# A change to a kernel

A Trainium2 kernel in raw Bass. Each change is traced through the code before it is run; then its result is given, and at the end why.

## The inputs

The reference program's inputs, by name, type and shape:

~~~text
x: float32 [16, 100, 256]
ctx_1024: float32 [16, 361, 256]
L0_xattn_Wq: float32 [256, 256]
L0_xattn_bq: float32 [256]
L0_xattn_Wk: float32 [256, 256]
L0_xattn_bk: float32 [256]
L0_xattn_Wv: float32 [256, 256]
L0_xattn_bv: float32 [256]
L0_xattn_Wo: float32 [256, 256]
L0_xattn_bo: float32 [256]
L0_ffn_gate_w: float32 [32, 256]
L0_ffn_gate_bias: float32 [32]
L0_ffn_w_gate: float32 [32, 128, 256]
L0_ffn_w_up: float32 [32, 128, 256]
L0_ffn_w_down: float32 [32, 256, 128]
L0_ffn_sh_gate: float32 [256, 256]
L0_ffn_sh_up: float32 [256, 256]
L0_ffn_sh_down: float32 [256, 256]
~~~

## The kernel

This version passes the check below. Parts that the changes do not touch are left out, as marked.

~~~python
import math
from contextlib import ExitStack
import concourse.bass as bass
from concourse import mybir
ALU = mybir.AluOpType
ACT = mybir.ActivationFunctionType
AX = mybir.AxisListType
F32 = mybir.dt.float32
F32R = mybir.dt.float32r
BF16 = mybir.dt.bfloat16
I32 = mybir.dt.int32
U32 = mybir.dt.uint32
P = 128
D = 256
KC = D // P
NB = 16
S = 100
NG = 4
BG = NB // NG
TG = BG * S
T = NB * S
NH = 16
DH = D // NH
RG = 4
NE = 32
NX = NE + 2
FI = 128
# ... lines 28 to 31 left out
EPS = 1e-5
ROUTE_SCALE = 2.5
CST = P + TG + BG
MASKED = -1e30
# ... lines 36 to 41 stand in the diff
CAP = T + P
DUMMY = NE * CAP
SINK = T
TILES = 132
RING = 12
# ... lines 47 to 52 stand in the diff
NP = NB // 2
def block_kernel(nc, x, ctx_t, w_attn, w_gate_t, col_bias, row_bias, gate_bias, w_exp, consts, out_t):
    slots = nc.dram_tensor("slots", (DUMMY + P, ROW), F32).ap()
    sums = [nc.dram_tensor(f"sums{i}", (SINK + P, D), F32).ap() for i in range(NSUM)]
    with ExitStack() as top:
        sem = lambda name: top.enter_context(nc.semaphore(name))
        ps = top.enter_context(nc.psum_tensor("ps", [P, 8, 512], F32))
        used = [0]
        def tile(stack, name, shape, dt=F32):
            used[0] += -(-math.prod(shape[1:]) * (2 if dt is BF16 else 4) // 32) * 32
            return stack.enter_context(nc.sbuf_tensor(name, shape, dt))
        keep = lambda name, shape, dt=F32: tile(top, name, shape, dt)
        x_all = keep("x_all", [S, NB, D])
        h_all = keep("h_all", [P, KC, T])
# ... lines 67 to 70 left out
        ident = cst[:, 0:128]
        mask_f = cst[:, 128:128 + TG]
        minus_half = cst[0:S, 528:532]
# ... lines 74 to 77 left out
        ebase = keep("ebase", [S, 2, NE])
# ... lines 79 to 81 left out
        rt = keep("rt", [S, 6, 2 * NE])
# ... lines 83 to 90 left out
        run = keep("run", [S, NE], BF16)
# ... lines 92 to 98 left out
        tab = keep("tab", [1, 2, TILES], I32)
# ... lines 100 to 116 stand in the diff
        part = ExitStack()
        before = used[0]
        tmp = lambda name, shape, dt=F32: tile(part, name, shape, dt)
# ... lines 120 to 130 stand in the diff
        nm = tmp("nm", [S, NH])
# ... lines 132 to 137 stand in the diff
        nmr2 = tmp("nmr2", [S, 4])
        part.close()
        room = used[0] - before
        before = used[0]
# ... lines 142 to 145 left out
        ats = keep("ats", [P, 2, P])
# ... lines 147 to 161 stand in the diff
        part.close()
        fin = top.enter_context(nc.sbuf_tensor("fin", [S, NG, NSUM, BG, D], F32))
# ... lines 164 to 180 stand in the diff
        proj_psum = sem("proj_psum"); x1_ready = sem("x1_ready")
        st2_done = sem("st2_done"); mv2_done = sem("mv2_done"); var2_ready = sem("var2_ready"); shift_ready = sem("shift_ready")
        rstd2_ready = sem("rstd2_ready"); id_ready = sem("id_ready"); h1_ready = sem("h1_ready")
        ht_psum = sem("ht_psum"); ht_ready = sem("ht_ready")
        logit_psum = sem("logit_psum"); tanh_ready = sem("tanh_ready"); step = sem("routing_step")
        mask_ready = sem("mask_ready"); weights_ready = sem("weights_ready"); pos_psum = sem("pos_psum"); pos_ready = sem("pos_ready"); dest_ready = sem("dest_ready")
        run_ready = sem("run_ready")
# ... lines 188 to 192 left out
        expert_in = sem("expert_in")
# ... lines 194 to 203 left out
        group_cols = lambda g: slice(g * TG, (g + 1) * TG)
        batch_cols = lambda B: slice(B * S, (B + 1) * S)
        of_group = lambda ap, g: ap[0:T, :].rearrange("(s b) d -> s b d", b=NB)[:, g * BG:(g + 1) * BG, :]
        def loaded(eng, ap, least, most):
            return nc.values_load_multi_w_load_instructions(
                ap, engines=[eng.engine], min_val=least, max_val=most, bass_reorder=False,
                skip_runtime_bounds_check_because="counts of rows and the clamped table cannot leave the bounds")[1]
        @block.sync
        def _(sp):
# ... lines 213 to 219 stand in the diff
            context_load(0)
# ... lines 221 to 240 stand in the diff
            for i in range(1, NSUM):
# ... lines 242 to 255 stand in the diff
                    sp.dma_start(slots[bass.ds(at, P), :], pad[:]).then_inc(pads_out, 16)
            for b in range(XR):
                sp.wait_ge(rows_out[b], 16 * TOPK * (NB // XR))
            sp.wait_ge(pads_out, 16 * NE)
# ... lines 260 to 275 left out
            for g in range(NG):
                for m in range(KC):
                    sp.wait_ge(y_ready, KC * g + m + 1)
                    sp.dma_start(out_t[m * P:(m + 1) * P, group_cols(g)], y_out[:, g, m, :]).then_inc(y_stored, 16)
            sp.wait_ge(y_stored, 16 * KC * NG)
        @block.gpsimd
        def _(pool):
# ... lines 283 to 306 stand in the diff
            pool.iota(thresholds[:], [[P, LEVELS]], base=0, channel_multiplier=0,
                      allow_small_or_imprecise_dtypes=True).then_inc(tables_ready, 1)
            def scale_of(B):
                pool.wait_ge(var2_ready, B + 1)
                pool.tensor_tensor(rstd2[:, B % 4:B % 4 + 1], ve2[:, B % 4:B % 4 + 1], minus_half[:, 0:1], ALU.pow).then_inc(rstd2_ready, 1)
            def rows_to_experts(B):
                pool.wait_ge(dest_ready, B // 2 + 1)
# ... lines 314 to 329 stand in the diff
            for j in range(TILES):
# ... lines 331 to 333 left out
                pool.indirect_dma_start(sums[j % NSUM][:], bass.IndirectOffsetOnAxis(ap=tin[:, j % RING, ID:ID + 1].bitcast(U32), axis=0),
                                        ysb[:, j % YR, :], None, compute_op=ALU.add, bounds_check=SINK - 1,
# ... lines 336 to 369 stand in the diff
            def turned_out(B, r):
                a.wait_ge(pt_psum, RG * B + r + 1)
# ... lines 372 to 374 left out
            def second_norm(B):
                a.wait_ge(shift_ready, B + 1)
                a.wait_ge(id_ready, B + 1)
                a.activation(xr[:, B % XR, 0:D], x_all[:, B, :], ACT.Identity, bias=nmr2[:, B % 4:B % 4 + 1],
                             scale=rstd2[:, B % 4:B % 4 + 1]).then_inc(h1_ready, 1)
# ... lines 380 to 383 left out
            def tanh_of_logits(B, bank, col):
                a.wait_ge(logit_psum, B + 1)
                if B >= 4 and B % 2 == 0:
                    a.wait_ge(weights_ready, B // 2 - 1)
# ... lines 388 to 395 stand in the diff
                turned_out(i, 0)
# ... lines 397 to 408 stand in the diff
                    a.wait_ge(sy_psum, n - 1)
                a.activation(sh_act[:, n % 2, :], ps[:, 4 * (n % 2), 0:TG], ACT.Tanh, scale=0.5).then_inc(sg_tanh, 1)
# ... lines 411 to 438 left out
            def turn(q, s):
                j = q * RING + s
                first = isinstance(q, int) and q == 0
                gate(q, s)
                if not (first and s < 1):
                    act_turned(j - 1, s - 1)
                if not (first and s < 2):
                    rows_done(j - 2, q if s >= 2 else q - 1, (s - 2) % RING)
# ... lines 447 to 454 left out
        @block.vector
# ... lines 456 to 505 stand in the diff
                v.wait_ge(score_psum, B + 1)
# ... lines 507 to 547 left out
            def route(p):
                R = lambda i: rt[:, i, :]
# ... lines 550 to 576 left out
                then(v.tensor_scalar(wsum[:, 1, :], wsum[:, 0, :], 1e-20, None, ALU.add))
                then(v.reciprocal(wsum[:, 0, :], wsum[:, 1, :]))
                v.wait_ge(h1_ready, 2 * p + 2)
# ... lines 580 to 591 stand in the diff
                then(v.scalar_tensor_tensor(rt[:, 0, :], rt[:, 4, :], TAKEN, rt[:, 5, :], ALU.is_equal, ALU.mult))
                then(*[v.max(best_d[:, b, :], rt[:, 0, b * NE:(b + 1) * NE]) for b in range(2)])
                v.wait_ge(weights_ready, p + 1)
                v.tensor_scalar(dest[:, slot:slot + 2, :], best_d[:], -1.0, None, ALU.add).then_inc(dest_ready, 1)
# ... lines 596 to 617 stand in the diff
                v.scalar_tensor_tensor(sh_act[:, s, :], sh_act[:, s, :], 1.0, ps[:, 4 * s, 0:TG], ALU.add, ALU.mult).then_inc(sg_open, 1)
                v.wait_ge(sg_open, n + 1)
                v.scalar_tensor_tensor(sh_act[:, s, :], sh_act[:, s, :], 0.5, ps[:, 4 * s + 1, 0:TG], ALU.mult, ALU.mult).then_inc(sg_act, 1)
            def shared_out(c):
                v.wait_ge(sy_psum, 2 * c + 2)
                v.tensor_copy(y_sh[:, :, group_cols(c)], ps[:, 2:2 + KC, 0:TG]).then_inc(sy_ready, 1)
# ... lines 624 to 641 stand in the diff
            then(v.tensor_tensor(over[:], ps[0:NE, 6, 64:64 + LEVELS], thresholds[:], ALU.is_gt))
            then(v.tensor_reduce(tiles_e[:], over[:], AX.X, ALU.add))
            v.tensor_scalar(shift_e[:], tiles_e[:], -float(P), float(CAP), ALU.mult, ALU.add).then_inc(tiles_ready, 1)
# ... lines 645 to 691 left out
            for g in range(NG):
# ... lines 693 to 695 left out
                for m in range(KC):
# ... lines 697 to 757 stand in the diff
                for k in range(KC):
# ... lines 759 to 811 stand in the diff
                last.then_inc(proj_psum, 1)
            def turn_rows(B):
                t.wait_ge(h1_ready, B + 1)
                if B >= 14:
                    t.wait_ge(x1_ready, NB)
                    t.wait_ge(ht_ready, B)
# ... lines 818 to 843 stand in the diff
                    t.wait_ge(shared_in, 16)
                    t.wait_ge(diff_ready, RG * NB)
# ... lines 846 to 856 left out
            def shared_down(n):
# ... lines 858 to 861 left out
                for m in range(KC):
                    last = t.matmul(ps[:, 2 + m, 0:TG], w_sh[:, e, 2 * D + m * P:2 * D + (m + 1) * P], sh_act[:, n % 2, :],
# ... lines 864 to 868 left out
            shared_gate_up(0)
# ... lines 870 to 876 stand in the diff
            t.wait_ge(tanh_ready, 15)
            turn_rows(15)
# ... lines 879 to 889 stand in the diff
            for i, m in enumerate((run[:], mask_m[:, 0, :], mask_m[:, 1, :])):
                last = t.matmul(ps[0:NE, 6, 64:64 + LEVELS], m, ones_b[:, 0:LEVELS], start=(i == 0), stop=(i == 2), skip_group_check=True)
            last.then_inc(count_psum, 1)
            shared_gate_up(3)
            t.wait_ge(tiles_ready, 1)
            t.matmul(ps[0:NE, 6, 0:TILES], upto[:], tiles_e[:].to_broadcast([NE, TILES]), start=True, stop=True,
                     skip_group_check=True).then_inc(begun_psum, 1)
# ... lines 897 to 899 left out
            t.matmul(ps[0:1, 6, TILES:2 * TILES], shift_e[:], begun[:], start=True, stop=True,
                     skip_group_check=True).then_inc(table_psum, 1)
            shared_down(3)
            for n in range(4, NS):
                shared_gate_up(n)
                shared_down(n)
            t.wait_ge(table_ready, 2)
            t.wait_ge(sy_ready, NG)
            t.wait_ge(expert_in, 16 * 6)
            def turn_tile(q, s, j):
                if not (isinstance(j, int) and j < 2):
                    t.wait_ge(lt_ready, j - 1)
                t.wait_ge(row_in[s], 16 * (q + 1))
                for k in range(KC):
                    last = t.transpose(ps[:, s % 2, k * P:(k + 1) * P], tin[:, s, k * P:(k + 1) * P], ident)
# ... lines 915 to 979 left out
def kernel(x, ctx_1024, L0_xattn_Wq, L0_xattn_bq, L0_xattn_Wk, L0_xattn_bk, L0_xattn_Wv, L0_xattn_bv, L0_xattn_Wo,
# ... lines 981 to 985 left out
    A = np.asarray
    rows = lambda w: A(w).reshape(KC, P, -1).transpose(1, 0, 2)
# ... lines 988 to 1010 left out
~~~

## The check

Each version is built for the chip and then run in the instruction-level simulator with its race detector on. The run must end, and the outputs must be finite and agree with the reference within bounds. A version can fail by a data race, a semaphore race, a deadlock, NaN or inf, wrong values, a read of memory that it has not written, or a refusal by the build. The simulator fills memory that was never written with NaN and refuses most reads of bytes that still belong to an earlier tile.

## Change 1, to the kernel above

~~~diff
--- before.py
+++ after.py
@@ -36,6 +36,7 @@
 TAKEN = -3e38
 NOWHERE = -2e38
 WEIGHT_ORDER = (1, 2, 0)
+PB = 2 * S
 ID = D
 WT = D + 1
 ROW = D + 1 + NE
@@ -47,6 +48,8 @@
 ROUNDS = TILES // RING
 LEVELS = T // P + 1
 XR = NB
+XN = 12
+EARLY = 22
 YR = 4
 NSUM = 3
 NS = 2 * NG
@@ -100,17 +103,7 @@
         pad_at = keep("pad_at", [1, NE], I32)
         sh_act = keep("sh_act", [P, 2, TG])
         part = ExitStack()
-        tmp = lambda name, shape, dt=F32: part.enter_context(nc.sbuf_tensor(name, shape, dt))
-        ctx_f = tmp("ctx_f", [P, KC, TG])
-        ctx_hi = tmp("ctx_hi", [P, KC, TG], F32R)
-        ctx_lo = tmp("ctx_lo", [P, KC, TG], F32R)
-        xn = tmp("xn", [S, BG, D])
-        xt_hi = tmp("xt_hi", [P, KC, TG], F32R)
-        xt_lo = tmp("xt_lo", [P, KC, TG], F32R)
-        st = tmp("st", [S, BG, 6])
-        mv = tmp("mv", [S, BG, 2])
-        ve = tmp("ve", [S, BG])
-        rstd = tmp("rstd", [S, BG])
+        xn = part.enter_context(nc.sbuf_tensor("xn", [S, XN, D], F32))
         part.close()
         y_sh = keep("y_sh", [P, KC, T])
         xr = keep("xr", [S, XR, ROW])
@@ -120,11 +113,12 @@
         prob = tmp("prob", [S, 2, RG, TG])
         pt = tmp("pt", [S, RG, TG])
         wo = tmp("wo", [P, KC, D])
-        rb_vo = tmp("rb_vo", [S, 2, D])
+        rb_o = tmp("rb_o", [S, D])
         ident_b = tmp("ident_b", [S, S], BF16)
         mask_b = tmp("mask_b", [S, TG], BF16)
         wg = tmp("wg", [P, KC, NE])
-        cb_qk = tmp("cb_qk", [P, 2, KC])
+        cb = tmp("cb", [P, 2, KC])
+        bv = tmp("bv", [P, KC])
         parity = tmp("parity", [P, 2])
         bias_k = tmp("bias_k", [P, 2, KC])
         ones_pad = tmp("ones_pad", [S, 2, 32])
@@ -132,6 +126,12 @@
         rden = tmp("rden", [P, KC, S])
         ot = tmp("ot", [P, KC, S])
         st2 = tmp("st2", [S, 6])
+        st = tmp("st", [S, BG, 6])
+        mv = tmp("mv", [S, NB, 2])
+        ve = tmp("ve", [S, NB])
+        rstd = tmp("rstd", [S, NB])
+        nmr = tmp("nmr", [S, NB])
+        bias_row = tmp("bias_row", [S, D])
         mv2 = tmp("mv2", [S, 4, 2])
         ve2 = tmp("ve2", [S, 4])
         rstd2 = tmp("rstd2", [S, 4])
@@ -147,15 +147,13 @@
         ysb = keep("ysb", [P, YR, D])
         keep("rest", [P, (room - (used[0] - before)) // 4])
         part = ExitStack()
+        part.enter_context(nc.sbuf_tensor("early", [P, EARLY, 3 * D], F32))
         tmp = lambda name, shape, dt=F32: part.enter_context(nc.sbuf_tensor(name, shape, dt))
+        ctx = tmp("ctx", [P, KC, T])
         wa = tmp("wa", [P, 3, KC, D])
-        wa_hi = tmp("wa_hi", [P, 3, KC, D], F32R)
-        wa_lo = tmp("wa_lo", [P, 3, KC, D], F32R)
-        q_g, k_g, v_g = [], [], []
-        for g in range(NG):
-            q_g.append(tmp(f"q{g}", [P, KC, TG]))
-            k_g.append(tmp(f"k{g}", [P, KC, 2, TG]))
-            v_g.append(tmp(f"v{g}", [S, BG, 2 * D]))
+        q_s = tmp("q_s", [P, KC, PB])
+        k_s = tmp("k_s", [P, KC, 2, PB])
+        v_s = tmp("v_s", [S, 2, 2 * D])
         part.close()
         part = ExitStack()
         w_all = part.enter_context(nc.sbuf_tensor("w_all", [P, NE, 3 * D], F32))
@@ -164,17 +162,15 @@
         y_out = top.enter_context(nc.sbuf_tensor("y_out", [P, NG, KC, TG], F32))
         const_in = sem("const_in"); weight_in = [sem(f"weight_in{i}") for i in range(4)]; gate_in = sem("gate_in"); bias_in = sem("bias_in")
         shared_in = sem("shared_in")
-        const_cast = sem("const_cast"); w_hi_ready = sem("w_hi_ready"); w_lo_ready = sem("w_lo_ready")
+        const_cast = sem("const_cast"); bias_v_in = sem("bias_v_in")
         parity_ready = sem("parity_ready"); bias_k_ready = sem("bias_k_ready")
         pads_ready = sem("pads_ready"); tables_ready = sem("tables_ready"); masks_ready = sem("masks_ready"); zero_pad = sem("zero_pad")
-        x_in = [sem(f"x_in{g}") for g in range(NG)]; ctx_in = sem("ctx_in")
+        x_in = [sem(f"x_in{g}") for g in range(NG)]; ctx_in = [sem(f"ctx_in{g}") for g in range(NG)]
         st_done = sem("st_done"); mv_done = sem("mv_done"); var_ready = sem("var_ready")
         rstd_ready = sem("rstd_ready"); xn_ready = sem("xn_ready"); xb_ready = sem("xb_ready")
-        ctx_hi_ready = sem("ctx_hi_ready"); ctx_lo_ready = sem("ctx_lo_ready")
-        k_psum = sem("k_psum"); k_even_ready = sem("k_even_ready"); k_odd_ready = sem("k_odd_ready")
-        xt_psum = sem("xt_psum"); xt_hi_ready = sem("xt_hi_ready"); xt_lo_ready = sem("xt_lo_ready")
-        v_psum = sem("v_psum"); v_ready = sem("v_ready")
-        q_psum = sem("q_psum"); q_ready = sem("q_ready")
+        nmr_ready = sem("nmr_ready"); xt_psum = sem("xt_psum"); xt_ready = sem("xt_ready")
+        k_psum = sem("k_psum"); k_ready = sem("k_ready"); q_psum = sem("q_psum"); q_ready = sem("q_ready")
+        v_psum = sem("v_psum"); v_ready = sem("v_ready"); bias_psum = sem("bias_psum"); bias_row_ready = sem("bias_row_ready")
         score_psum = sem("score_psum"); max_ready = sem("max_ready"); diff_ready = sem("diff_ready")
         prob_ready = sem("prob_ready"); pt_psum = sem("pt_psum"); pt_ready = sem("pt_ready")
         pv_psum = sem("pv_psum"); rden_ready = sem("rden_ready"); ot_ready = sem("ot_ready")
@@ -213,7 +209,7 @@
             def rows_load(g):
                 sp.dma_start(x_all[:, g * BG:(g + 1) * BG, :], x[:, g * BG:(g + 1) * BG, :]).then_inc(x_in[g], 16)
             def context_load(g):
-                sp.dma_start(ctx_f[:], ctx_t[:, :, group_cols(g)]).then_inc(ctx_in, 16)
+                sp.dma_start(ctx[:, :, group_cols(g)], ctx_t[:, :, group_cols(g)]).then_inc(ctx_in[g], 16)
             def experts_load(first, end):
                 sp.dma_start(w_all[:, first:end, :], w_exp[2 + first:2 + end].rearrange("e p n -> p e n")).then_inc(expert_in, 16)
             rows_load(0)
@@ -221,20 +217,20 @@
             sp.dma_start(cst[:], consts).then_inc(const_in, 16)
             for i in WEIGHT_ORDER:
                 sp.dma_start(wa[:, i, :, :], w_attn[:, i, :, :]).then_inc(weight_in[i], 16)
-            sp.dma_start(cb_qk[:], col_bias).then_inc(bias_in, 16)
-            sp.dma_start(rb_vo[:], row_bias.rearrange("(o a) d -> o a d", o=1).to_broadcast([S, 2, D])).then_inc(bias_in, 16)
+            sp.dma_start(cb[:], col_bias).then_inc(bias_in, 16)
             rows_load(1)
-            sp.wait_ge(ctx_lo_ready, 1)
-            context_load(1)
+            rows_load(2)
+            rows_load(3)
+            sp.dma_start(rb_o[:], row_bias[1:2, :].to_broadcast([S, D])).then_inc(bias_in, 16)
+            sp.dma_start(bv[:], row_bias[0].rearrange("(k p) -> p k", p=P), allow_slow_non_contiguous=True).then_inc(bias_v_in, 16)
+            sp.dma_start(wo[:], w_attn[:, 3, :, :]).then_inc(weight_in[3], 16)
+            for g in range(1, NG):
+                context_load(g)
             sp.dma_start(wg[:], w_gate_t).then_inc(gate_in, 16)
             sp.dma_start(gb[:], gate_bias.rearrange("(o e) -> o e", o=1).to_broadcast([S, NE])).then_inc(gate_in, 16)
-            sp.dma_start(wo[:], w_attn[:, 3, :, :]).then_inc(weight_in[3], 16)
-            rows_load(2)
-            rows_load(3)
-            for g in range(2, NG):
-                sp.wait_ge(ctx_lo_ready, g)
-                context_load(g)
             sp.dma_start(w_sh[:], w_exp[0:2].rearrange("e p n -> p e n")).then_inc(shared_in, 16)
+            for first in range(0, EARLY, EARLY // 2):
+                experts_load(first, first + EARLY // 2)
             sp.wait_ge(tables_ready, 1)
             sp.dma_start(slots[DUMMY:DUMMY + P, :], pad[:]).then_inc(pad_out0, 16)
             sp.dma_start(sums[0][SINK:SINK + P, :], pad[:, 0:D]).then_inc(zero_out, 16)
@@ -242,14 +238,13 @@
                 sp.dma_start(sums[i][0:13 * P, :].rearrange("(c p) d -> p c d", p=P),
                              pad[:, 0:D].unsqueeze(1).to_broadcast([P, 13, D])).then_inc(zero_out, 16)
                 sp.dma_start(sums[i][13 * P:, :], pad[0:P // 2, 0:D]).then_inc(zero_out, 16)
-            experts_load(30, 32)
-            sp.wait_ge(q_ready, KC * NG)
-            experts_load(0, 6)
-            for g, (first, end) in enumerate(((6, 11), (11, 17), (17, 23), (23, 30))):
-                sp.wait_ge(pv_psum, BG * (g + 1))
-                experts_load(first, end)
+            for g in range(NG):
                 sp.wait_ge(x1_ready, BG * (g + 1))
                 sp.dma_start(of_group(sums[0], g), x_all[:, g * BG:(g + 1) * BG, :]).then_inc(x1_out, 16)
+            sp.wait_ge(pv_psum, NB)
+            sp.wait_ge(score_psum, NB)
+            sp.wait_ge(v_psum, NP)
+            experts_load(EARLY, NE)
             sp.wait_ge(pad_ready, 1)
             for first in range(0, NE, 16):
                 for at in loaded(sp, pad_at[0:1, first:first + 16], 0, DUMMY):
@@ -283,24 +278,21 @@
             for p in range(2):
                 pool.memset(ones_pad[:, p, p * DH:(p + 1) * DH], 1.0).then_inc(pads_ready, 1)
                 pool.memset(ones_pad[:, p, (1 - p) * DH:(2 - p) * DH], 0.0).then_inc(pads_ready, 1)
-            for g in range(NG):
-                pool.memset(v_g[g][:].rearrange("p b (n a d) -> p (b n) a d", a=4, d=DH)[:, :, 1:3, :], 0.0).then_inc(pads_ready, 1)
+            pool.memset(v_s[:].rearrange("p b (n a d) -> p (b n) a d", a=4, d=DH)[:, :, 1:3, :], 0.0).then_inc(pads_ready, 1)
             pool.wait_ge(const_in, 16)
             for g in range(NG):
                 pool.wait_ge(var_ready, g + 1)
-                pool.tensor_tensor(rstd[:], ve[:], minus_half, ALU.pow).then_inc(rstd_ready, 1)
-                pool.wait_ge(ctx_hi_ready, g + 1)
-                pool.tensor_tensor(ctx_lo[:], ctx_f[:], f(ctx_hi[:]), ALU.subtract).then_inc(ctx_lo_ready, 1)
-                pool.wait_ge(bias_in, 32)
+                of_g = slice(g * BG, (g + 1) * BG)
+                pool.tensor_tensor(rstd[:, of_g], ve[:, of_g], minus_half, ALU.pow).then_inc(rstd_ready, 1)
+            def biased(g):
                 pool.wait_ge(xn_ready, BG * (g + 1))
                 rows = x_all[:, g * BG:(g + 1) * BG, :]
-                pool.tensor_tensor(rows, rows, rb_vo[:, 1, :].unsqueeze(1).to_broadcast([S, BG, D]), ALU.add).then_inc(xb_ready, 1)
+                pool.tensor_tensor(rows, rows, bias_row[:].unsqueeze(1).to_broadcast([S, BG, D]), ALU.add).then_inc(xb_ready, 1)
             pool.memset(pad[:], 0.0).then_inc(zero_pad, 1)
             pool.wait_ge(zero_pad, 1)
             pool.iota(pad[:, ID:ID + 1].bitcast(I32), [[1, 1]], base=SINK, channel_multiplier=1).then_inc(tables_ready, 1)
             pool.memset(ones_b[:], 1.0).then_inc(tables_ready, 1)
             pool.memset(ones_f[:], 1.0).then_inc(tables_ready, 1)
-            pool.memset(run[:], 0.0).then_inc(tables_ready, 1)
             pool.iota(ebase[:], [[0, 2], [CAP, NE]], base=1, channel_multiplier=0,
                       allow_small_or_imprecise_dtypes=True).then_inc(tables_ready, 1)
             pool.iota(jota[:], [[1, TILES]], base=0, channel_multiplier=0, allow_small_or_imprecise_dtypes=True).then_inc(tables_ready, 1)
@@ -314,16 +306,18 @@
                 for r in range(TOPK):
                     pool.indirect_dma_start(slots[:], bass.IndirectOffsetOnAxis(ap=dest[:, B % XR, r:r + 1], axis=0),
                                             xr[:, B % XR, :], None).then_inc(rows_out[B % XR], 16)
-            pool.wait_ge(xt_lo_ready, NG)
-            pool.wait_ge(v_psum, 2 * NG)
-            pool.wait_ge(q_psum, KC * NG)
             for B in range(NB):
                 pool.iota(xr[:, B, ID:ID + 1].bitcast(I32), [[1, 1]], base=B, channel_multiplier=NB).then_inc(id_ready, 1)
+            pool.wait_ge(bias_row_ready, 1)
+            biased(0)
+            biased(1)
             for B in range(NB):
                 scale_of(B)
-                if B >= 5:
-                    rows_to_experts(B - 5)
-            for B in range(NB - 5, NB):
+                if B in (0, 1):
+                    biased(2 + B)
+                if B >= 4:
+                    rows_to_experts(B - 4)
+            for B in range(NB - 4, NB):
                 rows_to_experts(B)
             pool.wait_ge(zero_out, 16 * (2 * NSUM - 1))
             pool.wait_ge(x1_out, 16 * NG)
@@ -336,34 +330,49 @@
                                         oob_is_err=False).then_inc(added[j % NSUM], 16)
         @block.scalar
         def _(a):
-            def context(g):
-                a.wait_ge(ctx_in, 16 * (g + 1))
-                a.activation(ctx_hi[:], ctx_f[:], ACT.Copy).then_inc(ctx_hi_ready, 1)
-            def projections(g):
-                a.wait_ge(xt_psum, g + 1)
-                a.activation(xt_hi[:], ps[:, 2:2 + KC, 0:TG], ACT.Copy).then_inc(xt_hi_ready, 1)
-                if g == 0:
-                    a.wait_ge(bias_k_ready, 1)
+            def normalised(p):
+                a.wait_ge(nmr_ready, p // 2 + 1)
+                if p >= XN // 2:
+                    a.wait_ge(xt_psum, p - XN // 2 + 1)
+                for B in (2 * p, 2 * p + 1):
+                    a.activation(xn[:, B % XN, :], x_all[:, B, :], ACT.Identity, bias=nmr[:, B:B + 1],
+                                 scale=rstd[:, B:B + 1]).then_inc(xn_ready, 1)
+            def xt_out(p, bank):
+                a.wait_ge(xt_psum, p + 1)
+                a.activation(h_all[:, :, p * PB:(p + 1) * PB], ps[:, bank, 0:KC * PB].rearrange("p (k t) -> p k t", k=KC),
+                             ACT.Copy).then_inc(xt_ready, 1)
+            def keys_out(p, bank):
+                a.wait_ge(k_psum, p + 1)
+                if p:
+                    a.wait_ge(score_psum, 2 * p)
                 for m in range(KC):
-                    a.wait_ge(k_psum, KC * g + m + 1)
-                    a.activation(k_g[g][:, m, 0, :], ps[:, m, 0:TG], ACT.Identity, bias=bias_k[:, 0, m:m + 1],
-                                 scale=parity[:, 0:1]).then_inc(k_even_ready, 1)
-                if g + 1 < NG:
-                    a.wait_ge(v_psum, 2 * g + 2)
-                    context(g + 1)
+                    for t in range(2):
+                        a.activation(k_s[:, m, t, :], ps[:, bank, m * PB:(m + 1) * PB], ACT.Identity, bias=bias_k[:, t, m:m + 1],
+                                     scale=parity[:, t:t + 1]).then_inc(k_ready, 1)
+            def queries_out(p, bank):
+                a.wait_ge(q_psum, p + 1)
                 for m in range(KC):
-                    a.wait_ge(q_psum, KC * g + m + 1)
-                    a.activation(q_g[g][:, m, :], ps[:, 6 + m, 0:TG], ACT.Identity,
-                                 bias=cb_qk[:, 0, m:m + 1]).then_inc(q_ready, 1)
-            context(0)
-            for i in WEIGHT_ORDER:
-                a.wait_ge(weight_in[i], 16)
-                a.activation(wa_hi[:, i, :, :], wa[:, i, :, :], ACT.Copy).then_inc(w_hi_ready, 1)
+                    a.activation(q_s[:, m, :], ps[:, bank, m * PB:(m + 1) * PB], ACT.Identity,
+                                 bias=cb[:, 0, m:m + 1]).then_inc(q_ready, 1)
+            def values_out(p, bank):
+                a.wait_ge(v_psum, p + 1)
+                if p:
+                    a.wait_ge(pv_psum, 2 * p)
+                a.activation(v_s[:].rearrange("p b (n a d) -> p (b n) a d", a=4, d=DH)[:, :, 0::3, :],
+                             ps[0:S, bank, :].rearrange("p (n t d) -> p n t d", t=2, d=DH), ACT.Copy).then_inc(v_ready, 1)
             a.wait_ge(const_in, 16)
             a.activation(ident_b[:], cst[0:S, 0:S], ACT.Copy).then_inc(const_cast, 1)
             a.activation(mask_b[:], mask_f[0:S, :], ACT.Copy).then_inc(const_cast, 1)
-            for g in range(NG):
-                projections(g)
+            normalised(0)
+            a.wait_ge(bias_k_ready, 2)
+            keys_out(0, 5)
+            xt_out(0, 4)
+            values_out(0, 7)
+            queries_out(0, 6)
+            normalised(1)
+            xt_out(1, 4)
+            normalised(2)
+            xt_out(2, 5)
             def exps(B, r):
                 a.wait_ge(diff_ready, RG * B + r + 1)
                 a.activation(prob[:, B % 2, r, :], prob[:, B % 2, r, :], ACT.Exp, scale=DH ** -0.5).then_inc(prob_ready, 1)
@@ -388,8 +397,11 @@
                 a.activation(th[:, B // 2 % 2, B % 2 * NE:(B % 2 + 1) * NE], ps[0:S, bank, col:col + NE], ACT.Tanh,
                              scale=0.5).then_inc(tanh_ready, 1)
             for i in range(NB):
+                p = i // 2
                 exps(i, 0)
                 exps(i, 1)
+                if i >= 2 and i % 2 == 0:
+                    values_out(p, 5)
                 if i >= 4:
                     a.wait_ge(pt_psum, RG * i + 1)
                     tanh_of_logits(i - 4, 4, TG)
@@ -397,12 +409,24 @@
                 exps(i, 2)
                 turned_out(i, 1)
                 exps(i, 3)
+                if i == 0:
+                    normalised(3)
+                    xt_out(3, 6)
+                    normalised(4)
+                    xt_out(4, 7)
                 turned_out(i, 2)
                 turned_out(i, 3)
+                if i < 3:
+                    normalised(5 + i)
                 if i >= 2:
                     second_norm(i - 2)
                 if i >= 3:
                     rows_turned(i - 3)
+                if i % 2 == 0 and p + 1 < NP:
+                    keys_out(p + 1, 4)
+                    queries_out(p + 1, 5)
+                if i in (1, 3, 5):
+                    xt_out(5 + i // 2, 4)
             def shared_tanh(n):
                 a.wait_ge(sg_psum, n + 1)
                 if n >= 2:
@@ -456,50 +480,31 @@
         def _(v):
             def group_stats(g):
                 v.wait_ge(x_in[g], 16)
+                if g:
+                    v.wait_ge(mv_done, BG * g)
                 for j in range(BG):
                     v.bn_stats(st[:, j, :], x_all[:, g * BG + j, :]).then_inc(st_done, 1)
                 v.wait_ge(st_done, BG * (g + 1))
                 for j in range(BG):
-                    v.bn_aggr(mv[:, j, :], st[:, j, :]).then_inc(mv_done, 1)
+                    v.bn_aggr(mv[:, g * BG + j, :], st[:, j, :]).then_inc(mv_done, 1)
                 v.wait_ge(mv_done, BG * (g + 1))
-                v.tensor_scalar(ve[:], mv[:, :, 1], EPS, None, ALU.add).then_inc(var_ready, 1)
-            def normalise_group(g):
+                v.tensor_scalar(ve[:, g * BG:(g + 1) * BG], mv[:, g * BG:(g + 1) * BG, 1], EPS, None, ALU.add).then_inc(var_ready, 1)
+            def shift_group(g):
                 v.wait_ge(rstd_ready, g + 1)
-                for j in range(BG):
-                    v.tensor_scalar(xn[:, j, :], x_all[:, g * BG + j, :], mv[:, j, 0:1], rstd[:, j:j + 1],
-                                    ALU.subtract, ALU.mult).then_inc(xn_ready, 1)
-            def projections(g):
-                more = g + 1 < NG
-                v.wait_ge(xt_hi_ready, g + 1)
-                v.tensor_tensor(xt_lo[:], ps[:, 2:2 + KC, 0:TG], f(xt_hi[:]), ALU.subtract).then_inc(xt_lo_ready, 1)
-                if more:
-                    group_stats(g + 1)
-                for m in range(KC):
-                    v.wait_ge(k_even_ready, KC * g + m + 1)
-                    v.tensor_scalar(k_g[g][:, m, 1, :], ps[:, m, 0:TG], cb_qk[:, 1, m:m + 1], parity[:, 1:2],
-                                    ALU.add, ALU.mult).then_inc(k_odd_ready, 1)
-                if more:
-                    normalise_group(g + 1)
-                for j in range(BG):
-                    if j % 2 == 0:
-                        v.wait_ge(v_psum, 2 * g + j // 2 + 1)
-                    by_head = lambda ap: ap.rearrange("p (n t d) -> p n t d", t=2, d=DH)
-                    v.tensor_tensor(v_g[g][:, j, :].rearrange("p (n a d) -> p n a d", a=4, d=DH)[:, :, 0::3, :],
-                                    by_head(ps[0:S, 4 + j // 2, (j % 2) * D:(j % 2 + 1) * D]), by_head(rb_vo[:, 0, :]),
-                                    ALU.add).then_inc(v_ready, 1)
+                of_g = slice(g * BG, (g + 1) * BG)
+                v.scalar_tensor_tensor(nmr[:, of_g], mv[:, of_g, 0], -1.0, rstd[:, of_g], ALU.mult, ALU.mult).then_inc(nmr_ready, 1)
             group_stats(0)
-            normalise_group(0)
             v.wait_ge(const_in, 16)
             v.tensor_reduce(parity[:], ident.rearrange("p (r t d) -> p t r d", t=2, d=DH), AX.XY, ALU.add).then_inc(parity_ready, 1)
-            for i, matrix in enumerate(WEIGHT_ORDER):
-                v.wait_ge(w_hi_ready, i + 1)
-                v.tensor_tensor(wa_lo[:, matrix, :, :], wa[:, matrix, :, :], f(wa_hi[:, matrix, :, :]),
-                                ALU.subtract).then_inc(w_lo_ready, 1)
+            shift_group(0)
             v.wait_ge(bias_in, 32)
             v.wait_ge(parity_ready, 1)
-            v.tensor_scalar(bias_k[:, 0, :], cb_qk[:, 1, :], parity[:, 0:1], None, ALU.mult).then_inc(bias_k_ready, 1)
-            for g in range(NG):
-                projections(g)
+            for t in range(2):
+                v.tensor_scalar(bias_k[:, t, :], cb[:, 1, :], parity[:, t:t + 1], None, ALU.mult).then_inc(bias_k_ready, 1)
+            for g in range(1, NG):
+                group_stats(g)
+                shift_group(g)
+            v.memset(run[:], 0.0).then_inc(run_ready, 1)
             v.tensor_scalar(upper_b[:], mask_f[0:S, 0:S], 0.0, None, ALU.is_lt).then_inc(masks_ready, 1)
             v.scalar_tensor_tensor(upto[:], mask_f[0:NE, 0:NE], 0.0, ident[0:NE, 0:NE], ALU.is_lt, ALU.add).then_inc(masks_ready, 1)
             def maximum(B):
@@ -580,12 +585,12 @@
                 slot = 2 * p % XR
                 v.scalar_tensor_tensor(xr[:, slot:slot + 2, WT:], by_batch(R(3)), ROUTE_SCALE / 2,
                                        wsum[:, 0, :].unsqueeze(2).to_broadcast([S, 2, NE]), ALU.mult, ALU.mult).then_inc(weights_ready, 1)
-            def positions_read(p):
+            def positions_read(p, bank):
                 if p == 0:
-                    v.wait_ge(tables_ready, 7)
+                    v.wait_ge(tables_ready, 6)
                 v.wait_ge(pos_psum, p + 1)
                 by_batch = lambda ap: ap.rearrange("p (b e) -> p b e", e=NE)
-                v.tensor_tensor(by_batch(rt[:, 5, :]), by_batch(ps[0:S, 6, TG:TG + 2 * NE]), ebase[:], ALU.add).then_inc(pos_ready, 1)
+                v.tensor_tensor(by_batch(rt[:, 5, :]), by_batch(ps[0:S, bank, TG:TG + 2 * NE]), ebase[:], ALU.add).then_inc(pos_ready, 1)
             def destinations(p):
                 slot = 2 * p % XR
                 v.wait_ge(pos_ready, p + 1)
@@ -596,22 +601,26 @@
                 if p + 1 < NP:
                     then(v.tensor_tensor(run_mid[:], mask_m[:, 0, :], mask_m[:, 1, :], ALU.add))
                     v.tensor_tensor(run[:], run[:], run_mid[:], ALU.add).then_inc(run_ready, 1)
+            def row_of_biases():
+                v.wait_ge(bias_psum, 1)
+                v.tensor_tensor(bias_row[:], ps[0:S, 7, 0:D], rb_o[:], ALU.add).then_inc(bias_row_ready, 1)
             for i in range(NB):
                 maximum(i)
                 differences(i)
+                if i == 0:
+                    row_of_biases()
                 if i >= 2:
                     residual(i - 2)
+                if i >= 5 and i % 2 == 1:
+                    route((i - 5) // 2)
                 if i >= 6 and i % 2 == 0:
-                    route(i // 2 - 3)
+                    v.wait_ge(pt_ready, RG * i + 2)
+                    positions_read((i - 6) // 2, 5)
+                    destinations((i - 6) // 2)
                 if i >= 2:
                     shift(i - 2)
                 if i >= 1:
-                    v.wait_ge(pv_psum, i)
-                    if i >= 7 and i % 2 == 1:
-                        positions_read((i - 7) // 2)
                     outputs_scaled(i - 1)
-                if i >= 7 and i % 2 == 1:
-                    destinations((i - 7) // 2)
             def shared_gate(n):
                 s = n % 2
                 v.wait_ge(sg_tanh, n + 1)
@@ -624,18 +633,17 @@
             residual(14)
             outputs_scaled(15)
             shift(14)
-            route(5)
+            positions_read(5, 6)
+            destinations(5)
             residual(15)
             shift(15)
+            route(6)
             shared_gate(0)
-            positions_read(5)
-            destinations(5)
-            route(6)
             shared_gate(1)
-            positions_read(6)
+            positions_read(6, 6)
             destinations(6)
             route(7)
-            positions_read(7)
+            positions_read(7, 6)
             destinations(7)
             v.wait_ge(count_psum, 1)
             v.scalar_tensor_tensor(pad_at[:], ps[0:1, 6, 0:NE], -1.0, ebase[0:1, 0, :], ALU.add, ALU.add).then_inc(pad_ready, 1)
@@ -697,61 +705,46 @@
                     v.tensor_tensor(y_out[:, g, m, :], ps[:, 2 * g + m, 0:TG], y_sh[:, m, group_cols(g)], ALU.add).then_inc(y_ready, 1)
         @block.tensor
         def _(t):
-            def product(out, pairs):
-                n = 3 * len(pairs)
-                i = 0
-                for w_h, w_l, m_h, m_l in pairs:
-                    for w, m in ((w_h, m_h), (w_h, m_l), (w_l, m_h)):
-                        last = t.matmul(out, w, m, start=(i == 0), stop=(i == n - 1))
-                        i += 1
-                return last
-            t.wait_ge(const_in, 16)
-            for g in range(NG):
-                t.wait_ge(xn_ready, BG * (g + 1))
-                if g:
-                    t.wait_ge(xt_lo_ready, g)
+            def turn_input(p, bank):
+                t.wait_ge(xn_ready, 2 * p + 2)
                 for k in range(KC):
-                    for j in range(BG):
-                        last = t.transpose(ps[:, 2 + k, j * S:(j + 1) * S], xn[:, j, k * P:(k + 1) * P], ident[0:S, 0:S])
+                    for j in range(2):
+                        last = t.transpose(ps[:, bank, k * PB + j * S:k * PB + (j + 1) * S], xn[:, (2 * p + j) % XN, k * P:(k + 1) * P],
+                                           ident[0:S, 0:S])
                 last.then_inc(xt_psum, 1)
-                t.wait_ge(w_lo_ready, 1)
-                if g:
-                    t.wait_ge(k_odd_ready, KC * g)
-                t.wait_ge(ctx_hi_ready, g + 1)
-                t.wait_ge(ctx_lo_ready, g + 1)
+            def keys(p, bank):
                 for m in range(KC):
-                    w = lambda a, k: a[:, 1, k, m * P:(m + 1) * P]
-                    product(ps[:, m, 0:TG], [(w(wa_hi, k), w(wa_lo, k), ctx_hi[:, k, :], ctx_lo[:, k, :])
-                                             for k in range(KC)]).then_inc(k_psum, 1)
-                t.wait_ge(w_lo_ready, 2)
-                if g:
-                    t.wait_ge(v_ready, BG * g)
-                for j in range(BG):
-                    c = lambda a, k: a[:, k, j * S:(j + 1) * S]
-                    last = product(ps[0:S, 4 + j // 2, (j % 2) * D:(j % 2 + 1) * D],
-                                   [(c(ctx_hi, k), c(ctx_lo, k), wa_hi[:, 2, k, :], wa_lo[:, 2, k, :]) for k in range(KC)])
-                    if j % 2:
-                        last.then_inc(v_psum, 1)
-                t.wait_ge(w_lo_ready, 3)
-                t.wait_ge(xt_hi_ready, g + 1)
-                t.wait_ge(xt_lo_ready, g + 1)
-                if g:
-                    t.wait_ge(q_ready, KC * g)
+                    for k in range(KC):
+                        last = t.matmul(ps[:, bank, m * PB:(m + 1) * PB], wa[:, 1, k, m * P:(m + 1) * P], ctx[:, k, p * PB:(p + 1) * PB],
+                                        start=(k == 0), stop=(k == KC - 1), skip_group_check=True)
+                last.then_inc(k_psum, 1)
+            def queries(p, bank):
                 for m in range(KC):
-                    w = lambda a, k: a[:, 0, k, m * P:(m + 1) * P]
-                    product(ps[:, 6 + m, 0:TG], [(w(wa_hi, k), w(wa_lo, k), xt_hi[:, k, :], xt_lo[:, k, :])
-                                                 for k in range(KC)]).then_inc(q_psum, 1)
-            def scores(B):
+                    for k in range(KC):
+                        last = t.matmul(ps[:, bank, m * PB:(m + 1) * PB], wa[:, 0, k, m * P:(m + 1) * P], h_all[:, k, p * PB:(p + 1) * PB],
+                                        start=(k == 0), stop=(k == KC - 1), skip_group_check=True)
+                last.then_inc(q_psum, 1)
+            def values_projected(p, bank):
+                for j in range(2):
+                    for k in range(KC):
+                        last = t.matmul(ps[0:S, bank, j * D:(j + 1) * D], ctx[:, k, p * PB + j * S:p * PB + (j + 1) * S], wa[:, 2, k, :],
+                                        start=(k == 0), stop=(k == KC - 1), skip_group_check=True)
+                last.then_inc(v_psum, 1)
+            def scores(p, e):
+                B = 2 * p + e
                 if B:
                     t.wait_ge(diff_ready, RG * B)
                 for r in range(RG):
                     t.matmul(ps[0:S, r, 0:TG], ident_b[:], mask_b[:], start=True, stop=False, skip_group_check=True)
-                cols = batch_cols(B % BG)
+                if e == 0:
+                    t.wait_ge(k_ready, 4 * (p + 1))
+                    t.wait_ge(q_ready, KC * (p + 1))
+                cols = slice(e * S, (e + 1) * S)
                 for m in range(KC):
                     for r in range(RG):
                         rows = slice(32 * r, 32 * r + 32)
-                        last = t.matmul(ps[0:S, r, 2 * m * S:2 * (m + 1) * S], q_g[B // BG][rows, m, cols],
-                                        k_g[B // BG][rows, m, :, cols], start=False, stop=True, skip_group_check=True)
+                        last = t.matmul(ps[0:S, r, 2 * m * S:2 * (m + 1) * S], q_s[rows, m, cols], k_s[rows, m, :, cols],
+                                        start=False, stop=True, skip_group_check=True)
                 last.then_inc(score_psum, 1)
             def logits(B, bank, col):
                 t.wait_ge(ht_ready, B + 1)
@@ -759,53 +752,73 @@
                     last = t.matmul(ps[0:S, bank, col:col + NE], h_all[:, k, batch_cols(B)], wg[:, k, :], start=(k == 0),
                                     stop=(k == KC - 1), skip_group_check=True)
                 last.then_inc(logit_psum, 1)
-            def turn(B, r):
+            def turn(p, e, r):
+                B = 2 * p + e
                 n = RG * B + r
                 t.wait_ge(prob_ready, n + 1)
                 if n >= 2:
                     t.wait_ge(pt_ready, n - 1)
+                if r == 0:
+                    if e and p + 1 == NP:
+                        pass
+                    elif e:
+                        t.wait_ge(k_ready, 4 * (p + 2))
+                    else:
+                        t.wait_ge(xt_ready, 2 if p == 0 else min(5 + p, NP))
+                if r == 1:
+                    if e and p + 1 == NP:
+                        pass
+                    elif e:
+                        t.wait_ge(q_ready, KC * (p + 2))
+                    else:
+                        t.wait_ge(v_ready, p + 1)
+                        if p == 0:
+                            t.wait_ge(xt_ready, 3)
                 if r == 0 and B >= 4:
                     logits(B - 4, 4, TG)
                 if r == 2 and B >= 4:
                     t.wait_ge(tanh_ready, B - 3)
+                if r == 1 and e == 0 and p >= 3:
+                    positions(p - 3, 5).then_inc(pos_psum, 1)
+                if r == 3 and e == 0 and p >= 3:
+                    t.wait_ge(pos_ready, p - 2)
                 for j in range(4):
-                    last = t.transpose(ps[0:S, 4 + r % 2, j * S:(j + 1) * S], prob[:, B % 2, r, j * S:(j + 1) * S], ident[0:S, 0:S])
+                    last = t.transpose(ps[0:S, 4 + r % 2, j * S:(j + 1) * S], prob[:, e, r, j * S:(j + 1) * S], ident[0:S, 0:S])
                 last.then_inc(pt_psum, 1)
-            def positions(p):
+            def positions(p, bank):
                 t.wait_ge(mask_ready, p + 1)
-                if p:
-                    t.wait_ge(run_ready, p)
-                else:
-                    t.wait_ge(tables_ready, 7)
-                    t.wait_ge(masks_ready, 2)
-                cols = lambda b, n: ps[0:S, 6, TG + b * NE:TG + (b + n) * NE]
+                t.wait_ge(run_ready, p + 1)
+                cols = lambda b, n: ps[0:S, bank, TG + b * NE:TG + (b + n) * NE]
                 t.matmul(cols(0, 2), upper_b[:], mask_m[:].rearrange("p b e -> p (b e)"), start=True, stop=False, skip_group_check=True)
                 for b in range(2):
                     t.matmul(cols(b, 1), ones_b[:, 0:S], run[:], start=False, stop=(b == 0), skip_group_check=True)
                 return t.matmul(cols(1, 1), ones_b[:, 0:S], mask_m[:, 0, :], start=False, stop=True, skip_group_check=True)
-            def values(B):
+            def values(p, e):
+                B = 2 * p + e
                 t.wait_ge(pt_ready, RG * (B + 1))
                 if B:
                     t.wait_ge(ot_ready, B)
+                else:
+                    t.wait_ge(xt_ready, 4)
                 for m in range(KC):
-                    for p in range(2):
+                    for u in range(2):
                         for r in range(RG):
-                            h = 8 * m + 2 * r + p
-                            t.matmul(ps[32 * r:32 * r + 32, 6, m * S:(m + 1) * S], v_g[B // BG][:, B % BG, 32 * h:32 * h + 32],
-                                     pt[:, r, (2 * m + p) * S:(2 * m + p + 1) * S], start=(p == 0), stop=(p == 1),
+                            h = 8 * m + 2 * r + u
+                            t.matmul(ps[32 * r:32 * r + 32, 6, m * S:(m + 1) * S], v_s[:, e, 32 * h:32 * h + 32],
+                                     pt[:, r, (2 * m + u) * S:(2 * m + u + 1) * S], start=(u == 0), stop=(u == 1),
                                      skip_group_check=True)
-                if B >= 6 and B % 2 == 0:
-                    positions(B // 2 - 3).then_inc(pos_psum, 1)
-                for p in range(2):
+                for u in range(2):
                     for r in range(RG):
-                        last = t.matmul(ps[32 * r:32 * r + 32, 6, KC * S:2 * KC * S], ones_pad[:, p, :],
-                                        pt[:, r, :].rearrange("k (m p q) -> k m p q", m=KC, p=2)[:, :, p, :],
-                                        start=(p == 0), stop=(p == 1), skip_group_check=True)
+                        last = t.matmul(ps[32 * r:32 * r + 32, 6, KC * S:2 * KC * S], ones_pad[:, u, :],
+                                        pt[:, r, :].rearrange("k (m u q) -> k m u q", m=KC, u=2)[:, :, u, :],
+                                        start=(u == 0), stop=(u == 1), skip_group_check=True)
                 last.then_inc(pv_psum, 1)
             def project(B):
                 t.wait_ge(ot_ready, B + 1)
                 if B:
                     t.wait_ge(x1_ready, B)
+                else:
+                    t.wait_ge(bias_row_ready, 1)
                 for k in range(KC):
                     last = t.matmul(ps[0:S, 7, 0:D], ot[:, k, :], wo[:, k, :], start=(k == 0), stop=(k == KC - 1),
                                     skip_group_check=True)
@@ -818,26 +831,68 @@
                 for k in range(KC):
                     last = t.transpose(ps[:, 7, D + k * S:D + (k + 1) * S], xr[:, B % XR, k * P:(k + 1) * P], ident[0:S, 0:S])
                 last.then_inc(ht_psum, 1)
+            t.wait_ge(const_in, 16)
+            t.wait_ge(ctx_in[0], 16)
+            t.wait_ge(weight_in[1], 16)
+            keys(0, 5)
+            t.wait_ge(weight_in[2], 16)
+            values_projected(0, 7)
+            turn_input(0, 4)
+            t.wait_ge(weight_in[0], 16)
+            t.wait_ge(xt_ready, 1)
+            queries(0, 6)
             t.wait_ge(const_cast, 2)
-            t.wait_ge(weight_in[3], 16)
-            t.wait_ge(gate_in, 32)
-            t.wait_ge(k_odd_ready, KC * NG)
-            t.wait_ge(v_ready, NB)
-            t.wait_ge(q_ready, KC * NG)
-            t.wait_ge(pads_ready, 4 + NG)
-            scores(0)
-            for i in range(NB):
-                turn(i, 0)
-                turn(i, 1)
+            t.wait_ge(pads_ready, 5)
+            scores(0, 0)
+            turn_input(1, 4)
+            turn_input(2, 5)
+            t.wait_ge(v_ready, 1)
+            def iteration(p, e):
+                i = 2 * p + e
+                turn(p, e, 0)
+                turn(p, e, 1)
                 if i + 1 < NB:
-                    scores(i + 1)
-                turn(i, 2)
-                turn(i, 3)
+                    scores(p + e, 1 - e)
+                if i == 0:
+                    turn_input(3, 6)
+                    turn_input(4, 7)
+                    t.wait_ge(xt_ready, 5)
+                    t.wait_ge(weight_in[3], 16)
+                    t.wait_ge(bias_v_in, 16)
+                    for k in range(KC):
+                        last = t.matmul(ps[0:S, 7, 0:D], bv[:, k:k + 1].to_broadcast([P, S]), wo[:, k, :], start=(k == 0),
+                                        stop=(k == KC - 1), skip_group_check=True)
+                    last.then_inc(bias_psum, 1)
+                turn(p, e, 2)
+                turn(p, e, 3)
                 if i:
                     project(i - 1)
                 if i >= 3:
                     turn_rows(i - 3)
-                values(i)
+                if p + 1 == NP:
+                    pass
+                elif e == 0:
+                    t.wait_ge(pt_ready, RG * i + 3)
+                    keys(p + 1, 4)
+                    t.wait_ge(pt_ready, RG * i + 4)
+                    queries(p + 1, 5)
+                else:
+                    if p < 3:
+                        t.wait_ge(pt_ready, RG * i + 3)
+                        turn_input(5 + p, 4)
+                    t.wait_ge(pt_ready, RG * i + 4)
+                    values_projected(p + 1, 5)
+                values(p, e)
+            for p in range(NP):
+                if p % 2 and p + 1 < NP:
+                    t.wait_ge(ctx_in[(p + 1) // 2], 16)
+                if p == 2:
+                    t.wait_ge(gate_in, 32)
+                if p == 3:
+                    t.wait_ge(tables_ready, 6)
+                    t.wait_ge(masks_ready, 2)
+                iteration(p, 0)
+                iteration(p, 1)
             def shared_gate_up(n):
                 c, e = n // 2, n % 2
                 if n == 0:
@@ -870,7 +925,7 @@
             t.wait_ge(tanh_ready, 13)
             logits(13, 4, TG)
             t.wait_ge(ot_ready, NB)
-            positions(5).then_inc(pos_psum, 1)
+            positions(5, 6).then_inc(pos_psum, 1)
             turn_rows(14)
             shared_gate_up(1)
             logits(14, 7, D + KC * S)
@@ -879,11 +934,11 @@
             shared_down(0)
             logits(15, 7, D + KC * S)
             t.wait_ge(dest_ready, 6)
-            positions(6).then_inc(pos_psum, 1)
+            positions(6, 6).then_inc(pos_psum, 1)
             shared_gate_up(2)
             shared_down(1)
             t.wait_ge(dest_ready, 7)
-            positions(7).then_inc(pos_psum, 1)
+            positions(7, 6).then_inc(pos_psum, 1)
             t.wait_ge(dest_ready, 8)
             for i, m in enumerate((run[:], mask_m[:, 0, :], mask_m[:, 1, :])):
                 t.matmul(ps[0:1, 6, 0:NE], ones_b[:, 0:1], m, start=(i == 0), stop=(i == 2), skip_group_check=True)
~~~

### Trace

**Step 1. The hunks in order.**
- Constants `PB=200`, `XN=12`, `EARLY=22` are added.
- The first `part` shrinks to `xn` [S,12,D].
- The second `part` swaps `rb_vo` for `rb_o`, renames `cb`, and gains `bv`, `st`, `mv`, `ve`, `rstd`, `nmr`, `bias_row`.
- The third `part` becomes `early`, `ctx`, `wa`, `q_s`, `k_s`, `v_s`.
- Semaphores: the hi/lo ones go. `bias_v_in`, `nmr_ready`, `xt_ready`, `k_ready`, `bias_psum`, `bias_row_ready` and a list `ctx_in` come.
- SP: the load order and `experts_load` calls change.
- Pool: one `v_s` memset, no `run` memset, `biased(g)`, lag 5 becomes 4.
- ACT: `normalised`, `xt_out`, `keys_out`, `queries_out`, `values_out`.
- DVE: `group_stats`, `shift_group`, the `run` memset, `row_of_biases`, `positions_read(p, bank)`, a new loop order.
- PE: per-pair `turn_input`, `keys`, `queries`, `values_projected` on banks 4 to 7, positions in bank 5.

**Step 2. Overlays.** `xn` takes 12·256·4 = 12288 bytes. `y_sh`, allocated in the same place, takes 2·1600·4 = 12800, so `xr` is not touched and the early `id` iotas into `xr` need no wait on `xn`.
In the third part, `early` is 22·3072 = 67584, `ctx` 12800, `wa` 6144, `q_s` 1600, `k_s` 3200, `v_s` 4096: 95424 in all. `w_all` is 32·3072 = 98304. Experts 0 to 21 fall exactly on `early`, which nothing reads or writes, so the unwaited loads meet nothing. `experts_load(EARLY, NE)` covers the rest, behind `pv_psum` 16, `score_psum` 16, `v_psum` 8. The last scores imply that every key and query matmul has read `wa` and `ctx`; the last values cover `v_s`. These waits close it.

**Step 3. Small counters.** `bias_in`: `cb` and `rb_o` give 32, as waited. `pads_ready`: 2·2+1 = 5, as waited. `tables_ready`: `pad` id, `ones_b`, `ones_f`, `ebase`, `jota`, `thresholds` give 6, as waited. `run_ready`: the memset gives 1 and `destinations(0..6)` give 7 more; `positions(7)` waits 8. The `run` update in `destinations(0)` follows the memset through `run_ready`, PE, `pos_psum`, DVE. All agree.

**Step 4. Expert loads and their count.** The loads on `expert_in` are now:
`for first in range(0, EARLY, EARLY // 2): experts_load(first, first + EARLY // 2)`, which runs for `first` = 0 and 11, two DMAs; and `experts_load(EARLY, NE)`, one DMA.
Each is one `dma_start` with `.then_inc(expert_in, 16)`, so the semaphore ends at 48. Before, there were `experts_load(30, 32)`, `experts_load(0, 6)` and four in the loop: six, or 96.
The consumer is `t.wait_ge(expert_in, 16 * 6)`, just before `turn_tile`, and no hunk touches it. Could a left-out line supply the other 48? Those lines are unchanged, and the printed old loads already made exactly 96. The old wait was for all six, so nothing further is expected from left-out code. The Trainium skill's DMA page has a DMA post 16 in total whatever the number of engines used, so splitting adds nothing. The PE queue stops at 48 of 96.

**Step 5. What hangs behind it.** PE never issues a tile's transposes or an expert matmul. The pool's scatter-adds of `ysb` wait for work that PE has not begun, and SP's `y_ready` and `y_stored` waits stay short. The run cannot end. It remains to see whether something fails earlier.

**Step 6. PSUM in the prologue.** `keys(0,5)`, `values_projected(0,7)`, `turn_input(0,4)` use fresh banks. `queries(0,6)` waits `xt_ready` 1, after which bank 4 may take `turn_input(1,4)`. `scores(0,0)` waits `k_ready` 4, freeing bank 5 for `turn_input(2,5)`. `turn(0,0,0)` waits `xt_ready` 2, r=1 waits 3. `turn_input(3,6)` follows `q_ready` 2 and `turn_input(4,7)` follows `v_ready` 1. The bias product in bank 7 waits `xt_ready` 5, and `project(0)` waits `bias_row_ready`.

**Step 7. A middle pair, p=3, i=6.** PE r=0 waits `xt_ready` 8, made by `xt_out(7,4)` at ACT i=5. r=1 waits `v_ready` 4, from `values_out(3,5)` after `pv_psum` 6. Then `positions(0,5)` writes columns 400 to 463, and `mask_ready` 1 came from `route(0)` at DVE i=5. DVE waits `pt_ready` 26 and reads; PE r=3 waits `pos_ready` 1 before writing bank 5 again. `keys(4,4)` waits `pt_ready` 27, `queries(4,5)` waits 28. At i=7, r=0 waits `k_ready` 20 and r=1 `q_ready` 10. ACT overwrites `k_s` and `q_s` only after `score_psum` 8. No cycle or unordered pair appears.

**Step 8. h_all and xn reuse.** `xt_out` fills `h_all` columns. `rows_turned(B)` rewrites them at ACT i=B+3, while `queries` for that pair ran at least three trips earlier and ACT itself waited `q_psum`. `normalised(6)` reuses slots 0 and 1 after `xt_psum` 1. `biased(g)` writes `x_all` after `xn_ready` 4(g+1).

**Step 9. Pool order.** `biased(1)` needs `xn_ready` 8, from `normalised(3)` at ACT i=0. `scale_of(1)` precedes `biased(3)`, whose `xn_ready` 16 comes from `normalised(7)` at ACT i=2, ahead of `second_norm(0)` there. `rows_to_experts(0)` after `scale_of(4)` needs `dest_ready` 1, from DVE i=6 before `shift(4)`. At the end, `rows_to_experts(10)` needs `destinations(5)`, which precedes `shift(15)`. Nothing waits in a ring.

**Step 10. Values and removed waits.** `bv`@`wo` plus `rb_o` equals the old value bias carried through softmax weights that sum to one. `nmr` = -mean·rstd suits Identity with scale and bias. The removed `v.wait_ge(pv_psum, i)` stood before `outputs_scaled(i-1)`, whose body is left out. The printed call `outputs_scaled(15)` has no printed wait beside it, so no finding rests there.

**Step 11. Weighing.** The hang of Step 4 is certain on every schedule: 48 against 96. No earlier data race, semaphore race or bad read was found in the printed lines, and no operand looks illegal. The forecast is that the kernel gets through attention, routing and the shared experts, then stops for ever with PE at `t.wait_ge(expert_in, 16 * 6)`.

Verdict before the run: it deadlocks (chance of passing: 4 in 100).

### Result

The version deadlocked.

~~~text
DeadlockException: Deadlock detected!
simulate(): machine quiescent with 14 timeline(s) still parked — deadlock:
  The program has branches, so an instruction said to be still to come may never run.
  Core 0: PE is stuck at I-5784 (EventSemaphore, just before kernel.py:969): expert_in (Sem197) is 48 and must be >= 96. Everything found on this core that adds to it has run; SP I-91 (DMACopy, kernel.py:214) is the last in program order.
  Core 0: PL is stuck at I-1072 (RegisterMove, just before kernel.py:328): yt_ready (Sem22
~~~

## Trying a fix

Step 4 found this fault: PE's `expert_in` 48 against 96 is its three `experts_load` calls against the untouched `16 * 6`. Kernel.py:214 is their shared `dma_start`. The PL line, cut at `yt_ready`, fits step 5. The wait must count three; extra loads would only pad the count.

~~~diff
--- before.py
+++ after.py
@@ -961,5 +961,5 @@
             t.wait_ge(table_ready, 2)
             t.wait_ge(sy_ready, NG)
-            t.wait_ge(expert_in, 16 * 6)
+            t.wait_ge(expert_in, 16 * 3)
             def turn_tile(q, s, j):
                 if not (isinstance(j, int) and j < 2):
~~~

Three loads cover experts 0 to 10, 11 to 21 and 22 to 31, each adding 16, so 48 is reached only when all of `w_all` has landed. No space total or other semaphore changes. PE will now enter the expert tiles for the first time in this version, where a fault in the tile phase or a wrong value at the end could still show. The tile code itself is untouched, so a pass is likely. Chance of passing: 88 in 100.

The patched version passed the check.

The run confirms that the count of three lets the kernel finish with values within the bounds; it was not run on a chip. The patch cures the fault: PE still waits for all three loads before it reads `w_all`. It gives up no part of the change. No other printed wait on `expert_in` is left to mend. The change's other hunks passed only together, so none is proven alone.

## Why change 1 failed

A wait for all loads on one semaphore must ask for exactly what those loads add. The rule comes from the code and the message; the Trainium skill's DMA page agrees that a DMA's full completion is 16 here, however many engines carry it. Before the change, six loads met the `16 * 6`. On a chip the same wait could never be met, so the run would hang (not run).

The trace in hindsight. The forecast was right, and by the right cause: Step 4 decided it. Recounted and holding: 67584 for `early` and 95424 for the third part, `bias_in` 32, `pads_ready` 5, `tables_ready` 6, `run_ready` 8. Step 5 named the pool as blocked behind PE, and it was parked. Step 10 left open the removed `v.wait_ge(pv_psum, i)`, since the body of `outputs_scaled` is left out; the patched version, which differs from the failing one only in the count, settles that for the check. The same pass agrees with Steps 6 to 9: the check found no fault in that order and use of banks. It does not prove each argument there, and nothing was run on a chip.

To carry over. When a change adds, removes, merges or splits DMAs that increment one semaphore, count the new increments and compare them with every wait on that semaphore, including waits far away that the diff does not touch.
